# A change to a kernel

A Trainium2 kernel in raw Bass. Each change is traced through the code before it is run; then its result is given, and at the end why.

## The inputs

From the reference program:

~~~python
kernel_name = 'mk_macaron_d2_jaxref_r8_cb9c9f'
~~~

The reference program's inputs, by name, type and shape:

~~~text
L0_attn_hidden_states: float32 [1, 1024, 512]
L0_attn_in_proj_w: float32 [18560, 512]
L0_attn_conv_w: float32 [10240, 1, 4]
L0_attn_conv_b: float32 [10240]
L0_attn_dt_bias: float32 [128]
L0_attn_D: float32 [128]
L0_attn_norm_w: float32 [8192]
L0_attn_out_proj_w: float32 [512, 8192]
L0_ffn_kernel: bool [512, 512]
L0_ffn_scale: float32 []
L1_attn_Wq: float32 [512, 512]
L1_attn_Wk: float32 [128, 512]
L1_attn_Wv: float32 [128, 512]
L1_attn_Wo: float32 [512, 512]
L1_ffn_k0: bool [512, 512]
L1_ffn_s0: float32 []
L1_ffn_k1: bool [512, 512]
L1_ffn_s1: float32 []
L1_ffn_k2: bool [512, 512]
L1_ffn_s2: float32 []
~~~

## The kernel

This version passes the check below. Parts that the changes do not touch are left out, as marked.

~~~python
import math
from contextlib import ExitStack
import numpy as np
import concourse.bass as bass
from concourse import mybir
F32 = mybir.dt.float32
BF16 = mybir.dt.bfloat16
U8 = mybir.dt.uint8
I32 = mybir.dt.int32
ALU = mybir.AluOpType
ACT = mybir.ActivationFunctionType
AX = mybir.AxisListType
P = 128
S = 1024
D = 512
NT = S // P
KT = D // P
BANK = 512
# ... lines 19 to 21 left out
NS = 128
NG = 8
HG = NH // NG
INTER = NH * HD
GW = INTER // NG
# ... lines 27 to 33 left out
AH = 32
# ... lines 35 to 72 left out
def norm_parts(nc, env, ctx, name, shares=None):
    sb = lambda n, s: ctx.enter_context(nc.sbuf_tensor(f"{name}_{n}", s, F32))
# ... lines 75 to 81 left out
    L.stats_done, L.aggr_done, L.var_done, L.rstd_done, L.normed_done, L.turned_done, L.hT_done = kept_semaphores(
        nc, env, ctx, name, ("stats_done", "aggr_done", "var_done", "rstd_done", "normed_done", "turned_done", "hT_done"))
    return L
def measure(dve, L, X, t):
    dve.bn_stats(L.stats[:, t, :], X[:, t, :]).then_inc(L.stats_done, 1)
    dve.wait_ge(L.stats_done, t + 1)
# ... lines 88 to 93 left out
def normalize(dve, L, X, t):
# ... lines 95 to 97 left out
    dve.tensor_scalar(L.normed[:, t % 2, :], X[:, t, :], L.mean_var[:, t, 0:1], L.rstd[:, t:t + 1],
                      ALU.subtract, ALU.mult).then_inc(L.normed_done, 1)
# ... lines 100 to 104 left out
        last = pe.transpose(L.ps[t % 2][:, k, :], L.normed[:, t % 2, k * P:(k + 1) * P], env.ident[:])
    last.then_inc(L.turned_done, 1)
def keep_turned(act, L, hT, t):
    act.wait_ge(L.turned_done, t + 1)
    act.activation(hT[:, :, t * P:(t + 1) * P], L.ps[t % 2][:], ACT.Copy).then_inc(L.hT_done, 1)
def front(nc, env, X, hT, masks, small):
    with ExitStack() as ctx:
        sb = lambda n, s, t: ctx.enter_context(nc.sbuf_tensor(f"f_{n}", s, t))
# ... lines 113 to 138 left out
        def _(dve):
# ... lines 140 to 157 left out
            dve.tensor_copy(env.ident_bf[:], env.ident).then_inc(made, 1)
# ... lines 159 to 210 left out
def first_part(act, L, M, t):
    act.wait_ge(L.turned_done, t + 1)
    act.activation(M.src[:, 0, :, t * P:(t + 1) * P], L.ps[t % 2][:], ACT.Copy).then_inc(M.src_first, 1)
def first_rest(dve, L, M, t):
# ... lines 215 to 217 left out
    dve.tensor_tensor(M.src_rest[:, t % 2], L.ps[t % 2][:], M.src[:, 0, :, t * P:(t + 1) * P],
                      ALU.subtract).then_inc(L.hT_done, 1)
def second_part(act, L, M, t):
    act.wait_ge(L.hT_done, t + 1)
    act.activation(M.src[:, 1, :, t * P:(t + 1) * P], M.src_rest[:, t % 2], ACT.Copy).then_inc(M.src_second, 1)
def third_part(pool, M, t):
    pool.wait_ge(M.src_second, t + 1)
    pool.tensor_tensor(M.src[:, 2, :, t * P:(t + 1) * P], M.src_rest[:, t % 2], M.src[:, 1, :, t * P:(t + 1) * P],
                       ALU.subtract).then_inc(M.src_done, 1)
def mlp_parts(nc, env, ctx, name):
    NL = 3
    sb = lambda n, s, t: ctx.enter_context(nc.sbuf_tensor(f"{name}_{n}", s, t))
# ... lines 230 to 262 left out
    n, half, f = i // 8, i // 4 % 2, i % 4
# ... lines 264 to 270 left out
        for part in range(3):
# ... lines 272 to 285 left out
def hidden_rest(pool, M, i):
# ... lines 287 to 289 left out
    pool.tensor_tensor(M.rest[:, i % 2], M.whole[:, i % 2], hidden_part(M, i, 0), ALU.subtract).then_inc(M.h_rest, 1)
def hidden_second(act, M, i):
    act.wait_ge(M.h_rest, i + 1)
    act.activation(hidden_part(M, i, 1), M.rest[:, i % 2], ACT.Copy).then_inc(M.h_second, 1)
def hidden_third(dve, M, i):
    dve.wait_ge(M.h_second, i + 1)
    dve.tensor_tensor(hidden_part(M, i, 2), M.rest[:, i % 2], hidden_part(M, i, 1), ALU.subtract).then_inc(M.hidden_done, 1)
# ... lines 297 to 304 left out
        for part in range(3):
# ... lines 306 to 313 left out
    used, env.kept = env.kept, []
    with ExitStack() as ctx:
        sb = lambda n, s, t: ctx.enter_context(nc.sbuf_tensor(f"b_{n}", s, t))
# ... lines 317 to 460 left out
def back(nc, env, X, hT, mixed, out):
    with ExitStack() as ctx:
        sb = lambda n, s, t=F32: ctx.enter_context(nc.sbuf_tensor(f"e_{n}", s, t))
# ... lines 464 to 516 left out
        def _(act):
            def keep_mixed(t):
# ... lines 519 to 521 left out
                act.activation(oT[:, t % 2], ps_t[t % 2][:], ACT.Copy).then_inc(oT_done, 1)
# ... lines 523 to 581 left out
def mamba(nc, env, X, hT):
    CONV, GATE = "conv", "gate"
    PAIRS = ((CONV, XT), (CONV, 0), (GATE, 0), (CONV, 2), (GATE, 2), (CONV, 4), (GATE, 4), (CONV, 6), (GATE, 6))
# ... lines 585 to 594 left out
    with ExitStack() as ctx:
        sb = lambda n, s, t=F32: ctx.enter_context(nc.sbuf_tensor(f"m_{n}", s, t))
        sems = []
        def sem(n):
            sems.append(ctx.enter_context(nc.semaphore(f"m_{n}")))
            return sems[-1]
# ... lines 601 to 624 left out
        ps_x = ctx.enter_context(nc.psum_tensor("m_ps_x", [P, 2, BANK], F32))
# ... lines 626 to 644 left out
        dt_in, params_in, out_w_in = sem("dt_in"), sem("params_in"), sem("out_w_in")
        proj_w_in = [sem(f"proj_w_in{i}") for i in range(RING)]
        rows_out, mix_in, fade_in = sem("rows_out"), [sem(f"mix_in{i}") for i in range(3)], [sem("fade_in0"), sem("fade_in1")]
        dt_prod, dt_step, dt_acted, da_done, sums_done, sums_read = (
            sem("dt_prod"), sem("dt_step"), sem("dt_acted"), sem("da_done"), sem("sums_done"), sem("sums_read"))
        t_done, s_done, prod_done, p1_kept, u_done, c_done, raw_kept, first_tap, tap_step, conv_done, xbc_done = (
            sem("t_done"), sem("s_done"), sem("prod_done"), sem("p1_kept"), sem("u_done"), sem("c_done"), sem("raw_kept"), sem("first_tap"), sem("tap_step"), sem("conv_done"), sem("xbc_done"))
        gate_done, w_scaled = sem("gate_done"), sem("w_scaled")
        b_turned, b_done, cb_prod, cb_done = sem("b_turned"), sem("b_done"), sem("cb_prod"), sem("cb_done")
        x_turned, x_read, lag_done, exp_done, mix_done = (
            sem("x_turned"), sem("x_read"), sem("lag_done"), sem("exp_done"), sem("mix_done"))
        off_done, y_prod, y_step, y_summed, y_done = (
            sem("off_done"), sem("y_prod"), sem("y_step"), sem("y_summed"), sem("y_done"))
        dec_done, state_prod, state_faded, state_done = (
            sem("dec_done"), sem("state_prod"), sem("state_faded"), sem("state_done"))
        sq_done, sq_step, sq_summed, chunk_summed, ssq_prod, ms_done, rstd_done = (
            sem("sq_done"), sem("sq_step"), sem("sq_summed"), sem("chunk_summed"), sem("ssq_prod"), sem("ms_done"), sem("rstd_done"))
        out_prod, added = sem("out_prod"), sem("added")
# ... lines 663 to 689 left out
        def halves(p):
            kind, j = PAIRS[p]
# ... lines 692 to 698 left out
        def _(sp):
# ... lines 700 to 707 left out
            for q in range(2 * NG):
                rows = slice(q * NT, (q + 1) * NT)
                heads = slice(q * HU, (q + 1) * HU)
                sp.dma_start(env.cs_rows[rows].rearrange("c (h l) -> h c l", h=HU), cs_T[heads]).then_inc(rows_out, 16)
                sp.dma_start(env.fade_rows[rows].rearrange("c (h l) -> h c l", h=HU), fade_T[heads]).then_inc(rows_out, 16)
            sp.wait_ge(rows_out, 16 * 4 * NG)
            for g in range(NG):
                for u in range(NU):
# ... lines 716 to 725 left out
                    if c:
                        if U >= 2:
                            sp.wait_ge(y_step, read_at(U - 1))
                        for x in range(2):
                            sp.dma_start(fade[x * HD:(x + 1) * HD, u % 2],
                                         env.fade_rows[row, x * BANK:(x + 1) * BANK].partition_broadcast(HD)).then_inc(
                                             fade_in[u % 2], 16)
        @block.tensor
        def _(pe):
            def strassen(g, p):
# ... lines 736 to 754 left out
                elif p >= 2:
# ... lines 756 to 767 left out
                elif p >= 2:
# ... lines 769 to 782 left out
            def turn_b(g):
# ... lines 784 to 786 left out
                for c in range(NT):
                    last = pe.transpose(ps_x[:, c // 4, (c % 4) * P:(c % 4 + 1) * P],
# ... lines 789 to 797 left out
            def turn_x(g, u):
# ... lines 799 to 802 left out
                elif u:
# ... lines 804 to 844 left out
            def output(g, u):
# ... lines 846 to 852 left out
                elif u == 0:
# ... lines 854 to 894 left out
        def _(pool):
            def weight_sums(g, p):
# ... lines 897 to 901 left out
                elif p == 0 and g:
                    pool.wait_ge(mix_done, g * UG)
                elif p == 1:
# ... lines 905 to 909 left out
                elif p == 2 and g:
# ... lines 911 to 915 left out
                pool.tensor_tensor(out[:, 1], out[:, 0], a_11, ALU.subtract).then_inc(s_done, 1)
                pool.tensor_tensor(out[:, 2], a_11, a_21, ALU.subtract).then_inc(s_done, 1)
                pool.wait_ge(s_done, 4 * n + 3)
                pool.tensor_tensor(out[:, 3], a_12, out[:, 1], ALU.subtract).then_inc(s_done, 1)
# ... lines 920 to 965 left out
        def _(act):
            def keep_p1(g, p):
                kind, j = PAIRS[p]
# ... lines 969 to 973 left out
                elif p == 1 and g:
                    act.wait_ge(y_prod, g * UG)
                elif kind == CONV and p >= 3:
                    act.wait_ge(conv_done, g * CT + convs_before(p))
                elif kind == GATE and j == 2:
                    act.wait_ge(conv_done, g * CT + 2)
                elif kind == GATE and j == 0 and g:
                    act.wait_ge(out_prod, g * UG)
                    act.wait_ge(sq_done, g * UG)
                elif kind == GATE and g == 0 and j == 4:
                    act.wait_ge(sums_done, 4)
                elif kind == GATE and g == 0 and j == 6:
                    act.wait_ge(rows_out, 16 * 4 * NG)
                act.activation(halves(p)[2], a, ACT.Copy).then_inc(p1_kept, 1)
            def keep_11(g, p):
                act.wait_ge(prod_done, prod_at(g, p) + 5)
                act.activation(halves(p)[0], banks[p % 2][0], ACT.Copy).then_inc(raw_kept, 1)
            def tap(g, p, n):
# ... lines 992 to 998 left out
                elif g and i == 1:
                    act.wait_ge(off_done, g * LATE)
                elif g and i == 2:
# ... lines 1002 to 1038 left out
            def scale_weights(g, tiles):
                act.wait_ge(out_w_in, 16 * (g + 1))
                for j in tiles:
                    act.activation(w_out[:, j, :], w_out[:, j, :], ACT.Copy, scale=norm_w[:, g, j:j + 1]).then_inc(w_scaled, 1)
# ... lines 1043 to 1048 left out
            for g in range(NG):
                for p in range(NP):
# ... lines 1051 to 1070 left out
                    if p == NP - 1:
                        act.wait_ge(b_turned, g + 1)
                        act.activation(b_tok[:], by_chunk(ps_x), ACT.Copy).then_inc(b_done, 1)
# ... lines 1074 to 1080 left out
                    if g == 0 and p == 3:
                        act.wait_ge(sums_done, 1)
                        act.activation(cs[:], by_chunk(ps_c), ACT.Copy).then_inc(sums_read, 1)
# ... lines 1084 to 1088 left out
                        act.activation(cs_T, by_chunk(ps_d), ACT.Copy).then_inc(sums_read, 1)
# ... lines 1090 to 1097 left out
        def _(dve):
# ... lines 1099 to 1118 left out
            def convolve(g, p, half):
# ... lines 1120 to 1123 left out
                for n in range(1, TAPS):
                    acc = xbc[:, j, n:S]
                    op = dve.scalar_tensor_tensor(out=acc, in0=src[:, 0:S - n],
# ... lines 1127 to 1141 left out
            def mixed(g, u):
# ... lines 1143 to 1145 left out
                dve.tensor_tensor(mix[:, u % 3], mix[:, u % 3], cb[:, c, :].unsqueeze(1).to_broadcast([P, HU, P]),
# ... lines 1147 to 1186 left out
            dve.tensor_tensor(t_3, b_22, t_1, ALU.subtract).then_inc(t_done, 1)
# ... lines 1188 to 1190 left out
            dve.tensor_tensor(t_4, b_21, t_2, ALU.subtract).then_inc(t_done, 1)
            dve.wait_ge(dt_prod, 1)
            dve.tensor_tensor(t_1, t_1, b_11, ALU.subtract).then_inc(t_done, 1)
# ... lines 1194 to 1216 left out
            for g in range(NG):
                for p in range(NP):
# ... lines 1219 to 1231 left out
                    if p == NP - 1:
                        dve.wait_ge(cb_prod, g + 1)
                        dve.tensor_tensor(cb[:], by_chunk(ps_d), env.upto[:].unsqueeze(1).to_broadcast([P, NT, P]),
# ... lines 1235 to 1255 left out
def attention(nc, env, X, hT):
    with ExitStack() as ctx:
        keep = lambda n, s, t=F32: ctx.enter_context(nc.sbuf_tensor(f"a_{n}", s, t))
        qT = keep("qT", [P, AH, S], BF16)
        kT = keep("kT", [P, KVH, S], BF16)
        v = keep("v", [P, NT, KVH, AD + 1])
        q_tok = keep("q_tok", [P, NT, AH, AD], BF16)
# ... lines 1263 to 1265 left out
        mixed = hT[:].rearrange("p k s -> p (k s)").rearrange("p (t h d) -> p t h d", t=NT, h=AH)
# ... lines 1267 to 1269 left out
def attention_inputs(nc, env, X, hT, qT, kT, v, q_tok, k_sums):
    HEADS = AH + KVH
    W = HEADS * AD
    GROUPS = HEADS // 8
    with ExitStack() as ctx:
        sb = lambda n, s, t=F32: ctx.enter_context(nc.sbuf_tensor(f"ai_{n}", s, t))
        sem = lambda n: ctx.enter_context(nc.semaphore(f"ai_{n}"))
# ... lines 1277 to 1281 left out
        part = sb("part", [P, 3, W], BF16)
# ... lines 1283 to 1288 left out
        k_one_done, summed, sums_done = sem("k_one_done"), sem("summed"), sem("sums_done")
        prod, copied, v_done, turned, out_done = sem("prod"), sem("copied"), sem("v_done"), sem("turned"), sem("out_done")
        q_rope, q_split, q_kept, q_stacked = sem("q_rope"), sem("q_split"), sem("q_kept"), sem("q_stacked")
        k_rope, k_split, k_stacked = sem("k_rope"), sem("k_split"), sem("k_stacked")
        x_out, ones_done = sem("x_out"), sem("ones_done")
# ... lines 1294 to 1300 left out
        def _(pe):
            for t in range(NT + 1):
# ... lines 1303 to 1311 left out
                if 1 <= t < NT:
# ... lines 1313 to 1315 left out
                    for j in range(KVH):
                        last = pe.matmul(ps_sum[:, j, :], k_one[:, j, 0:AD], k_one[:, j, :], start=(t == 1 and j == 0), stop=True,
                                         skip_group_check=True)
                    last.then_inc(summed, 1)
                if t >= 1:
                    pe.wait_ge(q_stacked, 3 * t)
                    pe.wait_ge(k_stacked, 3 * t)
                    for n in range(GROUPS):
                        if t >= 2:
                            pe.wait_ge(out_done, GROUPS * (t - 2) + n + 1)
                        for i in range(8):
                            last = pe.transpose(ps_t[n][:, i, :],
                                                stacked[:, 8 * n + i].rearrange("p s d -> p (s d)"), env.ident_bf[:])
                        last.then_inc(turned, 1)
        @block.scalar
        def _(act):
            for t in range(NT + 1):
                if t < NT:
# ... lines 1334 to 1337 left out
                    act.activation(qk[:, 0:AH, :], ps_q[:].rearrange("p (h d) -> p h d", d=AD), ACT.Copy).then_inc(copied, 1)
                    act.activation(qk[:, AH:, :], ps_kv[:, 0:KVH * AD].rearrange("p (h d) -> p h d", d=AD),
                                   ACT.Copy).then_inc(copied, 1)
                    act.activation(v[:, t, :, 0:AD], ps_kv[:, KVH * AD:].rearrange("p (h d) -> p h d", d=AD),
                                   ACT.Copy).then_inc(v_done, 1)
                if t >= 1:
                    for n in range(GROUPS):
                        act.wait_ge(turned, GROUPS * (t - 1) + n + 1)
                        out = qT[:, 8 * n:8 * n + 8, (t - 1) * P:t * P] if n < AH // 8 else kT[:, :, (t - 1) * P:t * P]
                        act.activation(out, ps_t[n][:], ACT.Copy).then_inc(out_done, 1)
        half = AD // 2
        by_head = part[:].rearrange("p n (h d) -> p n h d", d=AD)
        by_part = part[:].rearrange("p n (h d) -> p h n d", d=AD)
        def rotate(engine, rope, heads, t):
            over = lambda a, lo, hi: a[:, t, lo:hi].unsqueeze(1).to_broadcast([P, heads.stop - heads.start, hi - lo])
# ... lines 1353 to 1359 left out
        def split(engine, split_done, heads, t, n):
            cols = slice(heads.start * AD, heads.stop * AD)
            src = (qk_cos[:].rearrange("p h d -> p (h d)"), rest[:, 0], rest[:, 1])[n]
            if n:
                engine.wait_ge(split_done, 5 * t + 2 * n)
            engine.tensor_copy(part[:, n, cols], src[:, cols]).then_inc(split_done, 1)
            engine.wait_ge(split_done, 5 * t + 2 * n + 1)
            if n < 2:
                engine.tensor_tensor(rest[:, n, cols], src[:, cols], part[:, n, cols], ALU.subtract).then_inc(split_done, 1)
        Q_HEADS, K_HEADS = slice(0, AH), slice(AH, HEADS)
        @block.gpsimd
        def _(pool):
            pool.wait_ge(k_one_done, 1)
            for t in range(NT):
# ... lines 1374 to 1376 left out
                if t < NT - 1:
                    if t >= 1:
                        pool.wait_ge(summed, t)
                    pool.tensor_copy(k_one[:, :, 0:AD], by_head[:, 0, AH:, :]).then_inc(k_one_done, 1)
# ... lines 1381 to 1384 left out
                for lo, hi in K_RUNS:
                    pool.tensor_copy(stacked[:, AH:, lo:hi, :], by_part[:, AH:, 0:hi - lo, :]).then_inc(k_stacked, 1)
        @block.vector
        def _(dve):
# ... lines 1389 to 1394 left out
            for t in range(NT):
                dve.wait_ge(copied, 2 * t + 1)
                rotate(dve, q_rope, Q_HEADS, t)
                for n, lo, hi in Q_RUNS:
                    split(dve, q_split, Q_HEADS, t, n)
                    if n == 0:
                        dve.tensor_copy(q_tok[:, t], by_head[:, 0, 0:AH, :]).then_inc(q_kept, 1)
                        if t >= 1:
                            dve.wait_ge(turned, GROUPS * t)
                    dve.tensor_copy(stacked[:, 0:AH, lo:hi, :],
                                    by_head[:, n, 0:AH, :].unsqueeze(2).to_broadcast([P, AH, hi - lo, AD])).then_inc(q_stacked, 1)
# ... lines 1406 to 1411 left out
def attention_heads_general(nc, env, qT, kT, v, mixed):
    ROUNDS = TOPK // 8
    with ExitStack() as ctx:
        sb = lambda n, s, t=F32: ctx.enter_context(nc.sbuf_tensor(f"ag_{n}", s, t))
        sems = []
        def sem(n):
            sems.append(ctx.enter_context(nc.semaphore(f"ag_{n}")))
            return sems[-1]
        z = sb("z", [P, 2, S])
        e = sb("e", [P, 2, S])
# ... lines 1422 to 1427 left out
        ps_s = [ctx.enter_context(nc.psum_tensor(f"ag_ps_s{i}", [P, S], F32)) for i in range(2)]
        ps_t = [ctx.enter_context(nc.psum_tensor(f"ag_ps_t{i}", [P, 4, P], F32)) for i in range(2)]
        ps_o = [ctx.enter_context(nc.psum_tensor(f"ag_ps_o{i}", [P, AD], F32)) for i in range(2)]
        s_done, z_done, top_done, taken = (
            sem("s_done"), sem("z_done"), sem("top_done"), sem("taken"))
        bias_done, e_done, p_done, t_done, pT_done, o_done, inv_done, out_done = (
            sem("bias_done"), sem("e_done"), sem("p_done"), sem("t_done"), sem("pT_done"), sem("o_done"),
            sem("inv_done"), sem("out_done"))
# ... lines 1436 to 1440 left out
        def _(pe):
            def scores(h, j, t):
# ... lines 1443 to 1447 left out
                for n in range(0, L, BANK):
                    w = min(BANK, L - n)
                    diagonal = n + w == L
                    if diagonal:
                        pe.matmul(ps_s[t % 2][:, L - P:L], env.ident_bf[:], env.future_bf[:], start=True, stop=False,
                                  skip_group_check=True)
                    last = pe.matmul(ps_s[t % 2][:, n:n + w], qT[:, h, t * P:(t + 1) * P], kT[:, j, n:n + w],
                                     start=not diagonal, stop=True, skip_group_check=True)
# ... lines 1456 to 1479 left out
        def _(act):
            with act.If(act.value_load(env.redo, min_val=0, max_val=1) > 0):
                with act.Fori(0, AH) as h:
                    for t in range(NT):
# ... lines 1484 to 1486 left out
                        act.activation(z[:, t % 2, 0:L], ps_s[t % 2][:, 0:L], ACT.Copy).then_inc(z_done, 1)
# ... lines 1488 to 1495 left out
                        for q in range(NQ[t]):
# ... lines 1497 to 1499 left out
                            act.activation(pT[:, n % 2, 0:w, :], ps_t[n % 2][:, 0:w, :], ACT.Copy).then_inc(pT_done, 1)
        @block.vector
        def _(dve):
            TS = (NT - 1) * ROUNDS
            with dve.If(dve.value_load(env.redo, min_val=0, max_val=1) > 0):
                with dve.Fori(0, AH) as h:
# ... lines 1506 to 1536 left out
def check_extremes(nc, env, X, ps_x, used):
    with ExitStack() as ctx:
        sb = lambda n, s, t=F32: ctx.enter_context(nc.sbuf_tensor(f"ac_{n}", s, t))
# ... lines 1540 to 1542 left out
        ps_row = ps_x[0:1, 0:P]
# ... lines 1544 to 1574 left out
def attention_heads_fast(nc, env, X, qT, kT, v, mixed, q_tok, k_sums):
    W = NT - 1
# ... lines 1577 to 1580 left out
    CHUNKS = [(t, b) for t in range(NT) for b in range(0, t + 1, 4)]
    NCH = len(CHUNKS)
    LAST_CHUNK = [max(i for i, (u, _) in enumerate(CHUNKS) if u == t) for t in range(NT)]
    CHUNK_AHEAD = (0,)
    CHUNKS_FIRST = (1,)
    CHUNKS_AFTER_MARKED = ((), (), (), (), (), (7,), (9,), ())
    CHUNKS_AFTER_SCORES = ((), (2,), (3, 4), (5,), (6,), (8,), (10,), (11,))
    LATER = 1
    SWEEPS = ((0, 0), (1, 2), (0, 1), (1, 3))
    FIRST, LAST = -1, AH + 3
    order = [(n - back, k) for n in range(AH + 1) for back, k in SWEEPS if 0 <= n - back < AH]
    MOVE_AT = {hk: i for i, hk in enumerate(order)}
# ... lines 1593 to 1599 stand in the diff
        def sem(n):
            sems.append(ctx.enter_context(nc.semaphore(f"ah_{n}")))
            return sems[-1]
        z = sb("z", [P, RING, OFF[NT]])
        picked = env.picked
        table = sb("table", [P, 6, W])
        stats = sb("stats", [P, 2, 2, W])
        products = sb("products", [P, W, AD])
# ... lines 1608 to 1614 stand in the diff
        side = sb("side", [P, 3, W])
        kept = sb("kept", [P, 2, 2, W])
        moved_in = sb("moved_in", [P, 2, 2, W])
        between = sb("between", [P, 2, W])
        slope = sb("slope", [P, 3, W])
        toward = sb("toward", [P, 2, W])
        missed = sb("missed", [P, 2, W])
        far = sb("far", [P, 2, W])
        cut = sb("cut", [P, 2, W])
        taken_count = sb("taken_count", [P, AH, W])
        top = sb("top", [P, 2, 8])
        surplus = sb("surplus", [P, 2, 8], I32)
        ranks = sb("ranks", [P, 8])
        taken8 = sb("taken8", [P, 8])
        inv = sb("inv", [P, NT])
        ident_taken = sb("ident_taken", [P, P], BF16)
        ident_back = sb("ident_back", [P, P], BF16)
        minus_rows = sb("minus_rows", [P, P], BF16)
        spare = X[:].rearrange("p t d -> p (t d)")
# ... lines 1634 to 1640 stand in the diff
        ps_o = ctx.enter_context(nc.psum_tensor("ah_ps_o", [P, NT, AD + 1], F32))
        ps_x = ctx.enter_context(nc.psum_tensor("ah_ps_x", [P, BANK], F32))
        ps_sample = ps_x[:, 0:W * (AD + 1)].rearrange("p (t d) -> p t d", t=W)
        table_in, set_up = sem("table_in"), sem("set_up")
        s_done, z_done, sampled, stats_done, guessed = (
            sem("s_done"), sem("z_done"), sem("sampled"), sem("stats_done"), sem("guessed"))
# ... lines 1647 to 1656 stand in the diff
        live = lambda h: 0 <= h < AH
        z_at = lambda t: BANK * (t % 2) if t < 4 else 0
        m_at = lambda t: BANK * ((t + 1) % 2) if t < 4 else 0
        @block.sync
        def _(sp):
# ... lines 1662 to 1672 stand in the diff
                    last = pe.matmul(ps_sample[:, t - 1, :], qT[:, h, t * P:(t + 1) * P], k_sums[:, h // REP, t, :],
                                     start=t == 1, stop=True, skip_group_check=True)
                last.then_inc(sampled, 1)
            def scores(h, t):
                L, at = (t + 1) * P, z_at(t)
                done = h * NT + t - (0 < t < 4)
                if done:
                    pe.wait_ge(z_done, done)
                for n in range(0, L, BANK):
                    w = min(BANK, L - n)
                    diagonal = n + w == L
                    if diagonal:
                        pe.matmul(ps_z[:, at + L - P:at + L], env.ident_bf[:], env.future_bf[:], start=True, stop=False,
                                  skip_group_check=True)
                    last = pe.matmul(ps_z[:, at + n:at + n + w], qT[:, h, t * P:(t + 1) * P], kT[:, h // REP, n:n + w],
                                     start=not diagonal, stop=True, skip_group_check=True)
                last.then_inc(s_done, 1)
            def marked_scores(h, t):
# ... lines 1691 to 1695 left out
                for n in range(0, L, BANK):
                    w = min(BANK, L - n)
                    diagonal = n + w == L
                    if diagonal:
                        pe.matmul(ps_m[:, at + L - P:at + L], env.ident_bf[:], env.future_bf[:], start=True, stop=False,
                                  skip_group_check=True)
                    pe.matmul(ps_m[:, at + n:at + n + w], qT[:, h, t * P:(t + 1) * P], kT[:, h // REP, n:n + w],
                              start=not diagonal, stop=False, skip_group_check=True)
                for n in range(0, L, BANK):
                    w = min(BANK, L - n)
# ... lines 1706 to 1728 stand in the diff
                    for b in range(w):
# ... lines 1730 to 1736 stand in the diff
                                     start=False, stop=True, skip_group_check=True)
                if b0 + w == t + 1:
                    last = pe.matmul(out[:, w - 1, :], env.future_bf[:], env.ident_bf[:], start=False, stop=True,
                                     skip_group_check=True)
                last.then_inc(et_done, 1)
            def add_v(g):
                h, i = divmod(g, NCH)
# ... lines 1744 to 1748 left out
                for b in range(w):
                    last = pe.matmul(ps_o[:, t, :], eT[:, g % 3, b * P:(b + 1) * P], v[:, b0 + b, h // REP, :],
                                     start=i == 0 and b == 0, stop=b0 + b == t, skip_group_check=True)
                last.then_inc(av_done, 1)
            def turn_and_add(h, chunks):
                for i in chunks:
                    exponents(h, i)
                    if h * NCH + i >= 2:
                        add_v(h * NCH + i - 2)
            pe.wait_ge(set_up, SET_UP)
            for n in range(FIRST, LAST):
                if live(n - 3):
                    turn_and_add(n - 3, CHUNK_AHEAD)
                if live(n + 1):
                    scores(n + 1, 0)
                    sample(n + 1)
                if live(n - 3):
                    turn_and_add(n - 3, CHUNKS_FIRST)
                for t in range(1, NT):
                    if live(n - 2):
                        marked_scores(n - 2, t)
                    if live(n - 3):
# ... lines 1771 to 1778 stand in the diff
            add_v(AH * NCH - 1)
        @block.scalar
        def _(act):
            def count(h, k, t):
                if t == 1 and k == 0:
                    act.wait_ge(guessed, h + 1)
                elif t == 1:
# ... lines 1786 to 1792 left out
                               bias=trial[:, h % RING, 0, t - 1:t], scale=-1.0,
                               accum_out=signs[:, h % RING, t - 1:t]).then_inc(counted, 1)
            def exponential(g):
                t, b0 = CHUNKS[g % NCH]
                w = min(4, t + 1 - b0)
                act.wait_ge(et_done, g + 1)
                if g >= 3:
# ... lines 1800 to 1810 stand in the diff
                    for t in range(1, NT):
                        for i in EXP_BEFORE[at]:
# ... lines 1813 to 1825 stand in the diff
        def _(pool):
            steps = [0]
            mean, mean_square, squared_mean, reach, variance, root, offset = (guess[:, i] for i in range(7))
            def first_cut(h):
                at, r = steps[0], h % RING
                pool.wait_ge(stats_done, 3 * h + 3)
                pool.tensor_tensor(mean, stats[:, h % 2, 0], table[:, 3], ALU.mult).then_inc(own, 1)
# ... lines 1833 to 1837 left out
                pool.tensor_tensor(variance, mean_square, squared_mean, ALU.subtract).then_inc(own, 1)
# ... lines 1839 to 1847 left out
                pool.tensor_tensor(bracket[:, r, 0, 0], trial[:, r, 0], reach, ALU.subtract).then_inc(own, 1)
# ... lines 1849 to 1851 left out
            def move(h, k):
                at, r = steps[0], h % RING
                pool.wait_ge(counted, (MOVE_AT[h, k] + 1) * W)
                pool.tensor_tensor(trial[:, r, 1], signs[:, r], table[:, 2], ALU.subtract).then_inc(own, 1)
                pool.tensor_tensor(toward[:, 0], table[:, 4], signs[:, r], ALU.subtract).then_inc(own, 1)
# ... lines 1857 to 1861 left out
                pool.tensor_tensor(moved_in[:], trial[:, r].unsqueeze(1).to_broadcast([P, 2, 2, W]),
                                   side[:, 0:2].unsqueeze(2).to_broadcast([P, 2, 2, W]), ALU.mult).then_inc(own, 1)
                pool.wait_ge(own, at + 5)
                pool.tensor_tensor(kept[:], bracket[:, r], side[:, 1:3].unsqueeze(2).to_broadcast([P, 2, 2, W]),
# ... lines 1866 to 1872 left out
                pool.tensor_tensor(between[:], bracket[:, r, 1], bracket[:, r, 0], ALU.subtract).then_inc(own, 1)
# ... lines 1874 to 1885 left out
                    pool.wait_ge(moved, MOVE_AT[h, k] + 1)
                else:
                    if h >= 2:
                        pool.wait_ge(take_done, (h - 1) * W)
                    pool.tensor_tensor(cut[:, h % 2], trial[:, r, 0], slope[:, 2], ALU.add).then_inc(cut_done, 1)
                    pool.sem_inc(moved, 1)
# ... lines 1892 to 1906 stand in the diff
            for n in range(FIRST, LAST):
                if live(n - 2):
                    split_max(n - 2)
                if live(n + 1):
                    first_cut(n + 1)
                for back, k in SWEEPS:
                    if live(n - back):
                        move(n - back, k)
        @block.vector
        def _(dve):
            def sample(h):
# ... lines 1918 to 1920 left out
                if h:
                    dve.wait_ge(stats_done, 3 * h)
                dve.tensor_copy(stats[:, h % 2, 0], ps_sample[:, :, AD]).then_inc(stats_done, 1)
                dve.tensor_tensor(products[:], ps_sample[:, :, 0:AD], q_tok[:, 1:NT, h, :], ALU.mult).then_inc(stats_done, 1)
            def add_sample(h):
                dve.wait_ge(stats_done, 3 * h + 2)
                dve.tensor_reduce(stats[:, h % 2, 1], products[:], AX.X, ALU.add).then_inc(stats_done, 1)
            def evacuate(h, t):
                dve.wait_ge(s_done, h * NT + t + 1)
                if t == 0:
                    if h >= 4:
                        dve.wait_ge(split_done, h - 3)
                    dve.tensor_reduce(row_max[:, h % 4, 0:1], ps_z[:, 0:P], AX.X, ALU.max).then_inc(z_done, 1)
# ... lines 1934 to 1936 left out
                dve.tensor_scalar(z[:, h % RING, cols(t)], ps_z[:, z_at(t):z_at(t) + (t + 1) * P], 0.0, NEG, ALU.add, ALU.max,
                                  accum_out=row_max[:, h % 4, t:t + 1]).then_inc(z_done, 1)
# ... lines 1939 to 1952 left out
            def pick(h, t):
# ... lines 1954 to 1965 left out
                if h >= 2:
                    dve.wait_ge(et_done, (h - 2) * NCH + LAST_CHUNK[t] + 1)
# ... lines 1968 to 1970 left out
            def divide(h):
                dve.wait_ge(av_done, (h + 1) * NCH)
                if h:
                    dve.wait_ge(divided, h)
                dve.reciprocal(inv[:], ps_o[:, :, AD]).then_inc(inv_done, 1)
                dve.wait_ge(inv_done, h + 1)
                dve.tensor_tensor(mixed[:, :, h, :], ps_o[:, :, 0:AD], inv[:].unsqueeze(2).to_broadcast([P, NT, AD]),
                                  ALU.mult).then_inc(divided, 1)
            dve.memset(taken8[:], TAKEN).then_inc(set_up, 1)
# ... lines 1980 to 1991 stand in the diff
            dve.wait_ge(table_in, 32)
            dve.wait_ge(set_up, SET_UP)
            for n in range(FIRST, LAST):
                if live(n + 1):
                    evacuate(n + 1, 0)
                    sample(n + 1)
                    add_sample(n + 1)
                if live(n - 4):
                    divide(n - 4)
                if live(n - 2):
                    take(n - 2, 1)
                    take(n - 2, 2)
                for t in range(1, NT):
                    if live(n - 2):
                        pick(n - 2, t)
                    if live(n + 1):
                        evacuate(n + 1, t)
                    if live(n - 2) and t + 2 < NT:
                        take(n - 2, t + 2)
            divide(AH - 1)
            dve.wait_ge(take_done, AH * W)
# ... lines 2013 to 2015 left out
            dve.wait_ge(least_done, 2)
        program.close()
        check_extremes(nc, env, X, ps_x, sems)
def build(nc, args, out):
    with ExitStack() as ctx:
        env = Record()
# ... lines 2022 to 2027 stand in the diff
        X = sb("X", [P, NT, D])
        hT = sb("hT", [P, KT, S])
        masks = sb("masks", [P, 5, P])
        small = sb("small", [P, 5, 8])
        env.ident_bf = sb("ident_bf", [P, P], BF16)
        env.future_bf = sb("future_bf", [P, P], BF16)
        env.minus_rank = sb("minus_rank", [P, NH])
        env.ident, env.upto, env.after, env.ones = (masks[:, i] for i in range(4))
        env.factor, env.factor2, env.minus_factor = (small[:, i, 0:KT] for i in range(3))
        env.small_one = small[:, 0, 0:1]
        env.spare = masks[:, 4]
        env.half = sb("half", [P, 8])
        redo = sb("redo", [1, 1], I32)
        env.redo = redo[0:1, 0:1]
        extremes = sb("extremes", [P, 2, 8])
        env.spare8 = [extremes[:, i] for i in range(2)]
        env.least, env.most = (extremes[:, i, 0:NT - 1] for i in range(2))
        env.minus_half, env.eps = small[:, 3, :], small[:, 4, :]
# ... lines 2046 to 2052 left out
        env.qkv_tables = [w_q.rearrange("p (k n) -> p k n", k=KT), w_kv.rearrange("p (k n) -> p k n", k=KT),
                          cos.rearrange("p (t d) -> p t d", t=NT), sin.rearrange("p (t d) -> p t d", t=NT)]
        env.back_tables = [w_q.rearrange("p (k n) -> p k n", k=KT),
                           tables[:, 2048:3584].bitcast(U8).rearrange("p (n k f) -> p n k f", n=3, k=KT), tables[:, 3584:3587]]
        env.back_in = [ctx.enter_context(nc.semaphore(f"back_{n}")) for n in ("w_in", "bits_in", "scale_in")]
        env.back_in.append([ctx.enter_context(nc.semaphore(f"back_x_in{t}")) for t in range(NT)])
        env.picked = tables[:].bitcast(BF16).rearrange("p (n q) -> p n q", n=2)
# ... lines 2060 to 2062 left out
def constants():
# ... lines 2064 to 2082 left out
    angle = np.outer(np.arange(S, dtype=np.float32), inv_freq.astype(np.float32)).astype(np.float32)
# ... lines 2084 to 2092 left out
def layout(inp):
# ... lines 2094 to 2096 left out
    def per_group(a):
        n = a.shape[0]
        parts = (paired(a[:, :INTER]).reshape(n, NG, GW), a[:, INTER:INTER + NG * NS].reshape(n, NG, NS),
                 a[:, INTER + NG * NS:].reshape(n, NG, NS))
        return np.concatenate(parts, 2).transpose(1, 0, 2)
# ... lines 2102 to 2121 left out
def kernel(**inputs):
# ... lines 2123 to 2126 left out
    args = {n[3:]: nc.dram_tensor(n, a.shape, mybir.dt.from_np(a.dtype), kind="ExternalInput").ap()
            for n, a in arrays.items()}
    out = nc.dram_tensor("out", (S, D), F32, kind="ExternalOutput").ap()
    build(nc, args, out)
    r = run_bass_kernel_spmd(nc, [arrays], core_ids=[0])
    return r.results[0]["out"].reshape(1, S, D)
~~~

## The check

Each version is built for the chip and then run in the instruction-level simulator with its race detector on. The run must end, and the outputs must be finite and agree with the reference within bounds. A version can fail by a data race, a semaphore race, a deadlock, NaN or inf, wrong values, a read of memory that it has not written, or a refusal by the build. The simulator fills memory that was never written with NaN and refuses most reads of bytes that still belong to an earlier tile.

## Change 1, to the kernel above

~~~diff
--- before.py
+++ after.py
@@ -1593,7 +1593,6 @@
     sign_share = np.cumsum([0] + [t + 1 for _ in SWEEPS for t in range(1, NT)])
     sign_share = sign_share / sign_share[-1]
     EXP_BEFORE = [[i for i in range(NCH) if lo <= (i + 0.3) / NCH < hi] for lo, hi in zip(sign_share[:-1], sign_share[1:])]
-    ROWS_BEFORE = {14: 0, len(SWEEPS) * W: 1}
     with ExitStack() as ctx:
         sb = lambda n, s, t=F32: ctx.enter_context(nc.sbuf_tensor(f"ah_{n}", s, t))
         sems = []
@@ -1608,7 +1607,8 @@
         guess = sb("guess", [P, 7, W])
         row_max = sb("row_max", [P, 4, NT])
         row_rest = sb("row_rest", [P, NT])
-        rows = sb("rows", [P, S], BF16)
+        rows_even = sb("rows_even", [P, S], BF16)
+        parts = sb("parts", [P, 2, 3, NT], BF16)
         trial = sb("trial", [P, RING, 2, W])
         bracket = sb("bracket", [P, RING, 2, 2, W])
         signs = sb("signs", [P, RING, W])
@@ -1634,7 +1634,8 @@
         eT = spare[:, 0:3 * BANK].rearrange("p (r c) -> p r c", r=3)
         mark = spare[:, 3 * BANK:5 * BANK].bitcast(BF16).rearrange("p (r c) -> p r c", r=2)
         sign = spare[:, 5 * BANK:7 * BANK].bitcast(BF16).rearrange("p (r c) -> p r c", r=2)
-        parts = spare[:, 7 * BANK:8 * BANK].bitcast(BF16).rearrange("p (t q) -> p t q", t=NT)
+        rows_odd = spare[:, 7 * BANK:8 * BANK].bitcast(BF16)
+        rows = [r.rearrange("k (p t) -> k p t", t=NT) for r in (rows_even[:], rows_odd)]
         ps_z = ctx.enter_context(nc.psum_tensor("ah_ps_z", [P, S], F32))
         ps_m = ctx.enter_context(nc.psum_tensor("ah_ps_m", [P, S], F32))
         ps_e = [ctx.enter_context(nc.psum_tensor(f"ah_ps_e{i}", [P, 4, P], F32)) for i in range(2)]
@@ -1647,10 +1648,10 @@
         counted, moved, cut_done, own = sem("counted"), sem("moved"), sem("cut_done"), sem("own")
         take_done, marked, pick_step, pick_done, least_done = (
             sem("take_done"), sem("marked"), sem("pick_step"), sem("pick_done"), sem("least_done"))
-        split_done, row_done, rows_done = sem("split_done"), sem("row_done"), sem("rows_done")
+        split_done, parts_out, rows_in = sem("split_done"), [sem(f"parts_out{i}") for i in range(2)], [sem(f"rows_in{i}") for i in range(2)]
         et_done, exp_done, av_done, inv_done, divided = (
             sem("et_done"), sem("exp_done"), sem("av_done"), sem("inv_done"), sem("divided"))
-        SET_UP = 11
+        SET_UP = 13
         program = ctx.enter_context(ExitStack())
         block = program.enter_context(nc.Block())
         cols = lambda t: slice(OFF[t], OFF[t + 1])
@@ -1662,11 +1663,21 @@
             sp.dma_start(table[:], env.dram["cut_table"]).then_inc(table_in, 16)
             sp.dma_start(ranks[:], env.dram["ranks8"].partition_broadcast(P)).then_inc(table_in, 16)
             sp.wait_ge(table_in, 32)
+            sp.wait_ge(set_up, SET_UP)
+            for h in range(AH):
+                sp.wait_ge(split_done, h + 1)
+                if h >= 2:
+                    sp.wait_ge(rows_in[h % 2], 16 * (h // 2))
+                sp.dma_start(env.row_parts[h % 2], parts[:, h % 2]).then_inc(parts_out[h % 2], 16)
+                sp.wait_ge(parts_out[h % 2], 16 * (h // 2 + 1))
+                if h >= 2:
+                    sp.wait_ge(et_done, (h - 1) * NCH)
+                sp.dma_start(rows[h % 2][0:3], env.row_parts[h % 2].rearrange("p k t -> k p t")).then_inc(rows_in[h % 2], 16)
+            sp.wait_ge(rows_in[0], 16 * (AH // 2))
+            sp.wait_ge(rows_in[1], 16 * (AH // 2))
         @block.tensor
         def _(pe):
             def sample(h):
-                if h >= 4:
-                    pe.wait_ge(rows_done, 2 * (h - 3))
                 if h >= 1:
                     pe.wait_ge(stats_done, 3 * h)
                 for t in range(1, NT):
@@ -1706,23 +1717,13 @@
                     last = pe.matmul(ps_m[:, at + n:at + n + w], ident_taken[:], mark[:, (h * W + t) % 2, n:n + w], start=False, stop=True,
                                      skip_group_check=True)
                 last.then_inc(marked, 1)
-            def turned_rows(h, half):
-                pe.wait_ge(split_done, h + 1)
-                if half == 0 and h + 3 < AH:
-                    pe.wait_ge(stats_done, 3 * (h + 4))
-                elif half or h:
-                    pe.wait_ge(rows_done, 2 * h + half)
-                for t in range(4):
-                    last = pe.matmul(ps_x[:, t * P:(t + 1) * P], parts[:, 4 * half + t, :], env.ident_bf[:],
-                                     start=t == 0, stop=True, skip_group_check=True)
-                last.then_inc(row_done, 1)
             def exponents(h, i):
                 t, b0 = CHUNKS[i]
                 w = min(4, t + 1 - b0)
                 g = h * NCH + i
                 if g >= 2:
                     pe.wait_ge(exp_done, g - 1)
-                pe.wait_ge(rows_done, 2 * h + 1 + t // 4)
+                pe.wait_ge(rows_in[h % 2], 16 * (h // 2 + 1))
                 out = ps_e[g % 2]
                 if t:
                     pe.wait_ge(pick_done, h * W + t)
@@ -1730,7 +1731,7 @@
                         at = OFF[t] + (b0 + b) * P
                         pe.matmul(out[:, b, :], picked[:, h % 2, at:at + P], ident_back[:], start=b == 0, stop=False,
                                   skip_group_check=True)
-                pe.matmul(out[:, 0:w, :], minus_rows[:], rows[:, t * P:(t + 1) * P].unsqueeze(1).to_broadcast([P, w, P]),
+                pe.matmul(out[:, 0:w, :], minus_rows[0:4], rows[h % 2][0:4, :, t].unsqueeze(1).to_broadcast([4, w, P]),
                           start=t == 0, stop=False, skip_group_check=True)
                 for b in range(w):
                     last = pe.matmul(out[:, b, :], kT[:, h // REP, (b0 + b) * P:(b0 + b + 1) * P], qT[:, h, t * P:(t + 1) * P],
@@ -1771,8 +1772,6 @@
                         turn_and_add(n - 3, CHUNKS_AFTER_MARKED[t])
                     if live(n + 1):
                         scores(n + 1, t)
-                    if live(n - 2) and t in (2, 7):
-                        turned_rows(n - 2, t // 7)
                     if live(n - 3):
                         turn_and_add(n - 3, CHUNKS_AFTER_SCORES[t])
             add_v(AH * NCH - 2)
@@ -1800,11 +1799,6 @@
                     act.wait_ge(av_done, g - 2)
                 act.activation(eT[:, g % 3, 0:w * P], ps_e[g % 2][:, 0:w, :].rearrange("p b q -> p (b q)"), ACT.Exp,
                                scale=0.25).then_inc(exp_done, 1)
-            def row_out(h, half):
-                act.wait_ge(row_done, 2 * h + half + 1)
-                if h:
-                    act.wait_ge(et_done, (h - 1) * NCH + LAST_CHUNK[3 if half == 0 else 7] + 1)
-                act.activation(rows[:, half * BANK:(half + 1) * BANK], ps_x[:], ACT.Copy).then_inc(rows_done, 1)
             for n in range(FIRST, LAST):
                 at = 0
                 for back, k in SWEEPS:
@@ -1813,13 +1807,9 @@
                             g = (n - 3) * NCH + i - LATER
                             if 0 <= g < AH * NCH:
                                 exponential(g)
-                        if live(n - 2) and at in ROWS_BEFORE:
-                            row_out(n - 2, ROWS_BEFORE[at])
                         if live(n - back):
                             count(n - back, k, t)
                         at += 1
-                if live(n - 2):
-                    row_out(n - 2, ROWS_BEFORE[at])
             for g in range(AH * NCH - LATER, AH * NCH):
                 exponential(g)
         @block.gpsimd
@@ -1892,15 +1882,16 @@
             def split_max(h):
                 at = steps[0]
                 pool.wait_ge(z_done, (h + 1) * NT)
-                if h:
-                    pool.wait_ge(row_done, 2 * h)
-                pool.tensor_copy(parts[:, :, 0], row_max[:, h % 4]).then_inc(own, 1)
+                if h >= 2:
+                    pool.wait_ge(parts_out[h % 2], 16 * (h // 2))
+                part = parts[:, h % 2]
+                pool.tensor_copy(part[:, 0], row_max[:, h % 4]).then_inc(own, 1)
                 pool.wait_ge(own, at + 1)
-                pool.tensor_tensor(row_rest[:], row_max[:, h % 4], parts[:, :, 0], ALU.subtract).then_inc(own, 1)
+                pool.tensor_tensor(row_rest[:], row_max[:, h % 4], part[:, 0], ALU.subtract).then_inc(own, 1)
                 pool.wait_ge(own, at + 2)
-                pool.tensor_copy(parts[:, :, 1], row_rest[:]).then_inc(own, 1)
+                pool.tensor_copy(part[:, 1], row_rest[:]).then_inc(own, 1)
                 pool.wait_ge(own, at + 3)
-                pool.tensor_tensor(parts[:, :, 2], row_rest[:], parts[:, :, 1], ALU.subtract).then_inc(split_done, 1)
+                pool.tensor_tensor(part[:, 2], row_rest[:], part[:, 1], ALU.subtract).then_inc(split_done, 1)
                 steps[0] = at + 3
             pool.wait_ge(table_in, 32)
             pool.wait_ge(set_up, SET_UP)
@@ -1980,12 +1971,14 @@
             dve.memset(env.half[:], 0.5).then_inc(set_up, 1)
             dve.memset(far[:, 0], -FAR).then_inc(set_up, 1)
             dve.memset(far[:, 1], FAR).then_inc(set_up, 1)
-            dve.memset(parts, 0.0).then_inc(set_up, 1)
+            dve.memset(rows_even[0:4], 1.0).then_inc(set_up, 1)
+            dve.memset(rows_odd[0:4], 1.0).then_inc(set_up, 1)
             dve.memset(minus_rows[:], 0.0).then_inc(set_up, 1)
             dve.tensor_scalar(ident_taken[:], env.ident_bf[:], TAKEN, None, ALU.mult).then_inc(set_up, 1)
             dve.tensor_scalar(ident_back[:], env.ident_bf[:], BIG / TAKEN, None, ALU.mult).then_inc(set_up, 1)
-            dve.wait_ge(set_up, 8)
-            dve.memset(parts[:, 1:NT, 3], 1.0).then_inc(set_up, 1)
+            dve.wait_ge(set_up, 9)
+            dve.memset(rows[0][0:4, :, 0], 0.0).then_inc(set_up, 1)
+            dve.memset(rows[1][0:4, :, 0], 0.0).then_inc(set_up, 1)
             dve.memset(minus_rows[0:4, :], -BIG).then_inc(set_up, 1)
             dve.wait_ge(set_up, SET_UP - 1)
             dve.memset(minus_rows[0:3, :], -1.0).then_inc(set_up, 1)
@@ -2022,6 +2015,7 @@
         env.dram = args
         env.kept = []
         env.x_away = nc.dram_tensor("x_away", (S, D), F32, kind="Internal").ap()
+        env.row_parts = nc.dram_tensor("row_parts", (2, P, 3, NT), BF16, kind="Internal").ap()
         env.cs_rows = nc.dram_tensor("cs_rows", (2 * NG * NT, HU * P), F32, kind="Internal").ap()
         env.fade_rows = nc.dram_tensor("fade_rows", (2 * NG * NT, HU * P), F32, kind="Internal").ap()
         sb = lambda n, s, t=F32: ctx.enter_context(nc.sbuf_tensor(n, s, t))
~~~

### Trace

1. The diff in order.
- `ROWS_BEFORE` is deleted.
- `rows` [P,S] becomes `rows_even`, and `parts` becomes its own [P,2,3,NT] bf16 tensor.
- `spare[:, 7*BANK:8*BANK]` changes from `parts` to `rows_odd`. `rows` is now a list of two "k p t" views.
- Semaphores `row_done` and `rows_done` go. `parts_out[2]` and `rows_in[2]` come. SET_UP goes from 11 to 13.
- SP gains a loop over AH heads: parts to DRAM, then DRAM to rows.
- PE loses the `rows_done` wait in `sample`, loses `turned_rows`, and waits on `rows_in` in `exponents`. Its row matmul now has K=4.
- ACT loses `row_out`.
- Pool's `split_max` writes `parts[:, h % 2]` under a `parts_out` wait.
- DVE's setup memsets change.
- DRAM tensor `row_parts` (2,P,3,NT) is added.

2. Setup count. Does 13 match? First group: taken8, half, far 0, far 1, rows_even, rows_odd, minus_rows, ident_taken, ident_back, which is 9. `dve.wait_ge(set_up, 9)` asks for all nine. Then two zero memsets and `minus_rows[0:4]` give 12. `wait_ge(set_up, SET_UP - 1)` asks for 12, and `minus_rows[0:3]` gives 13. The old list gives 8, then 10, then 11 by the same count, so no other engine contributes. The overlapping pairs (1.0 then 0.0 at t=0; 0 then -BIG then -1) each have a wait between them.

3. Values. `minus_rows` rows 0 to 2 hold -1 and row 3 holds -BIG. Element (k,p,t) of `rows` lies at p*8+t, and 128*8 = 1024 = S. Row 3 is 0 for t=0 and 1 otherwise; the DMA touches only `[0:3]`, so row 3 survives all heads. The old row 3 came from `parts[:, 1:NT, 3] = 1.0` and was zero at t=0, which agrees. `row_parts.rearrange("p k t -> k p t")` is [3,128,8], the same shape as the destination, with parts in index k as `part[:, 0..2]` write them. The matmul gives -(p0+p1+p2) - BIG for query p of tile t > 0, and -(p0+p1+p2) for t=0, as before.

4. Does K=4 read unwritten bytes? Both operands stop at partition 4: `minus_rows[0:4]` and `rows[h % 2][0:4, :, t]`. Memsets cover 0:4 of both rows buffers, and `minus_rows` is memset whole. The moving AP is [4,w,128] with steps 0 and 8 in the free dimensions, at most 512 columns, both operands starting at partition 0. Output [P,w,P] fits one bank. Its neighbours have K=128 from partition 0 and therefore share row group 0, so these are not disjoint row tiles running side by side. The start flags are unchanged: t=0 starts here, t>0 starts on the `picked` matmul at b=0. This closes.

5. SP loop, first trips.
- h=0: waits split_done 1, sends `parts[:,0]` out, waits parts_out[0] >= 16, loads rows[0], rows_in[0] reaches 16.
- h=1: the same on slot 1.
- h=2: waits split_done 3 and rows_in[0] >= 16, so the h=0 load has finished reading `row_parts[0]` before it is overwritten. It then waits parts_out[0] >= 32, then et_done >= 12. NCH is 4 + 8 = 12, so 12 means all of head 0's readers of rows[0] are done.
- h=17: rows_in[1] >= 128 from heads 1,3,...,15 (8 loads), and et_done >= 192, heads 0 to 15.
- h=31: et_done >= 360, heads 0 to 29. The final waits are 256 = 16*16 on each slot.
The Trainium skill's page "DMA: Bandwidth & Descriptors" says a dependent DMA needs the first one's full completion count, and that two DMAs in flight sharing a semaphore can satisfy a wait early. Here the write to DRAM is waited on in full, and each semaphore has one DMA in flight: the next on parts_out[s] comes after the previous was waited on, and so for rows_in[s].

6. PE's wait `rows_in[h % 2] >= 16*(h//2+1)`. For head 5 it is 48, from heads 1, 3, 5. Could head 7's increments meet it? Head 7's load waits et_done >= 72, the end of head 5's exponents, which follow this wait. No.

7. Pool slot. `split_max(h)` for h=4 waits parts_out[0] >= 32, which is head 2's copy out. Head 4's copy needs split_done 5, so no ambiguity. All [P,3,NT] elements are written before split_done: each of the first three ops is waited on through own at+1, +2, +3, and the fourth increments split_done. But what of the fourth op's predecessor writing index 1? `wait_ge(own, at + 3)` covers it. This closes.

8. The old `wait_ge(row_done, 2*h)` also implied that head h-1's last op had finished reading `row_rest`. The new wait implies only head h-2. Is the overwrite of `row_rest` exposed? Reader and writer are both Pool instructions over the same partitions. The skill's page "GPSIMD Engine Reference" says a core starts N+1 when its share of N is finished, and the hazard it warns of is reading another core's partitions. Here each core overwrites only what it has itself finished reading. Seven moves' worth of other operations, with waits on `own`, also lie between. `row_max` slots: `evacuate(h,0)` waits split_done h-3, which is head h-4's split; the read of row_max precedes that through own at+2. This closes.

9. `ps_x`. With `turned_rows` and `row_out` gone, in this block PE writes it only in `sample(h)` and DVE reads it in its `sample`. PE waits stats_done >= 3*h, which covers both reads of head h-1. Head 0 has no earlier user in this block. No ACT access remains to collide with DVE in that bank.

10. Deadlock. PE iteration n starts with `exponents(n-3, 0)`. For n=8, head 5: needs split(5), which Pool issues first in its iteration 7, after z_done 48 from evacuate(5,...) in DVE iteration 4. It needs parts_out[1] >= 32 (head 3). SP for head 5 needs et_done 48, heads 0 to 3, finished by PE iteration 6. SP passes head 4 first, needing et_done 36. All dependencies point to earlier iterations. At the tail, heads 30 and 31 are used in n=33 and 34, with LAST=35 exclusive, and split(31) is at n=33. No cycle.

11. `rows_odd` lies in X. Neighbours `eT` (0:3 banks), `mark` (3:5), `sign` (5:7) do not reach bank 7. SP's first DMA into it follows set_up 13. The memset touches a subset of the bytes that the old `parts` memset touched; the preceding save of X is in left-out lines. SP's final waits ensure that no load into X is pending when the program closes, and PE's last reads precede its own end. Cleanup receives `sems`, to which `sem()` also appends the list members.

12. Legality and space. Both DMAs are plain HWDGE without cast, bf16 to bf16; SBUF partition stays dim 0. Inner runs are 48 and 16 bytes, only slow; 3*128 descriptors is far below 65,535. SBUF growth is 2*3*8*2 = 96 bytes per partition before padding; the full total cannot be formed. Semaphores grow by two. Remaining printed uses of `rows_done` or `row_done`: none.

13. Weighing. No fault was found. The riskiest new access is the DMA into `rows[h % 2][0:3]` while PE may read the same slot; `sp.wait_ge(et_done, (h - 1) * NCH)` closes it, and `pe.wait_ge(rows_in[h % 2], ...)` closes the other direction. Residual risk is in left-out lines and a tight SBUF total. The forecast is a pass.

Verdict before the run: it passes the check (chance of passing: 86 in 100).

### Result

The version passed the check.

## Why change 1 passed

A near version failed with a semaphore race:

~~~text
SemaphoreRace: SP (I-19111) increments semaphore 109:ah_rows_in from 16 to 32 and is not ordered after PE (I-19479)'s wait for it >= 16, which can be met by SP (I-19107) (incremented it to 16) and also by this update: on hardware the wait may pass after either.
~~~

From that version to this one:

~~~diff
--- before.py
+++ after.py
@@ -1649,5 +1649,5 @@
         take_done, marked, pick_step, pick_done, least_done = (
             sem("take_done"), sem("marked"), sem("pick_step"), sem("pick_done"), sem("least_done"))
-        split_done, parts_out, rows_in = sem("split_done"), sem("parts_out"), sem("rows_in")
+        split_done, parts_out, rows_in = sem("split_done"), [sem(f"parts_out{i}") for i in range(2)], [sem(f"rows_in{i}") for i in range(2)]
         et_done, exp_done, av_done, inv_done, divided = (
             sem("et_done"), sem("exp_done"), sem("av_done"), sem("inv_done"), sem("divided"))
@@ -1668,11 +1668,12 @@
                 sp.wait_ge(split_done, h + 1)
                 if h >= 2:
-                    sp.wait_ge(rows_in, 16 * (h - 1))
-                sp.dma_start(env.row_parts[h % 2], parts[:, h % 2]).then_inc(parts_out, 16)
-                sp.wait_ge(parts_out, 16 * (h + 1))
+                    sp.wait_ge(rows_in[h % 2], 16 * (h // 2))
+                sp.dma_start(env.row_parts[h % 2], parts[:, h % 2]).then_inc(parts_out[h % 2], 16)
+                sp.wait_ge(parts_out[h % 2], 16 * (h // 2 + 1))
                 if h >= 2:
                     sp.wait_ge(et_done, (h - 1) * NCH)
-                sp.dma_start(rows[h % 2][0:3], env.row_parts[h % 2].rearrange("p k t -> k p t")).then_inc(rows_in, 16)
-            sp.wait_ge(rows_in, 16 * AH)
+                sp.dma_start(rows[h % 2][0:3], env.row_parts[h % 2].rearrange("p k t -> k p t")).then_inc(rows_in[h % 2], 16)
+            sp.wait_ge(rows_in[0], 16 * (AH // 2))
+            sp.wait_ge(rows_in[1], 16 * (AH // 2))
         @block.tensor
         def _(pe):
@@ -1723,5 +1724,5 @@
                 if g >= 2:
                     pe.wait_ge(exp_done, g - 1)
-                pe.wait_ge(rows_in, 16 * (h + 1))
+                pe.wait_ge(rows_in[h % 2], 16 * (h // 2 + 1))
                 out = ps_e[g % 2]
                 if t:
@@ -1883,5 +1884,5 @@
                 pool.wait_ge(z_done, (h + 1) * NT)
                 if h >= 2:
-                    pool.wait_ge(parts_out, 16 * (h - 1))
+                    pool.wait_ge(parts_out[h % 2], 16 * (h // 2))
                 part = parts[:, h % 2]
                 pool.tensor_copy(part[:, 0], row_max[:, h % 4]).then_inc(own, 1)
~~~

The easiest place to break is the hand-over of the row maxima from SP's loads to PE. SP may load head h+1's rows while PE still waits for head h's, since `if h >= 2:` lets head 1 through with no wait on head 0's load or on PE.

In the near version both loads count on one `rows_in`. PE's wait for 16 can be met by head 0's load or by the update from 16 to 32, which is head 1's: each load adds 16, and I-19111 follows I-19107 by the four SP instructions of head 1. That is the message's race.

The list `rows_in[h % 2]` keeps them apart. The next increment on a slot is head h+2's. It follows `sp.wait_ge(et_done, (h + 1) * NCH)` in head h's terms, which PE reaches only after head h's `pe.wait_ge(rows_in[h % 2], 16 * (h // 2 + 1))`. The deciding rule, behind the message, is that no increment may also meet a wait if it is ordered neither after the wait nor after the increments that the wait counted.

On the chip (not run), the skill's DMA page says the sequencer posts 16 - k at once. If the views reach the chip with the three parts outermost, k is 3, and a load posts 13 before its rows land.

The trace in hindsight. Steps 5 and 6 decided it: one load in flight per `rows_in` slot, and head 7's load at `et_done >= 72` behind head 5's wait for 48. Step 8 is false at "Seven moves' worth of other operations": `SWEEPS` has four entries, so at most one `first_cut` and four moves lie between two `split_max` calls. Its closure stands without that count, on the waits on `own`: before `row_rest` is overwritten, Pool waits through own at+1 for its `tensor_copy`, a later Pool instruction than head h-1's last op. Step 11 rested on left-out lines for the save of X, and step 12 left the SBUF total open; the pass settles the simulator's race check of the first and the build's space check of the second.

To carry over. When a DMA replaces an engine's hand-over through two alternating buffers, check whether the next buffer's load can raise the semaphore before the consumer's wait for the current one has passed, without being ordered after the current load's completion; if so, give each buffer its own semaphore and order its reuse behind the consumer.
